# Transformer block with causal grouped attention and a top-four mixture of experts

A Trainium2 kernel in raw Bass, and a series of changes to it. Each change is traced through the code, then its result is given.

The kernel handles 1024 tokens: it normalises them, projects keys and the first batch's queries, routes each token to four of sixteen experts and runs a shared expert on all of them. Afterwards it walks four batches of causal attention, and beside each head group the engines work through slots of 128 gathered expert rows. The sync queue brings expert weights into the two places of `wraw`. The scalar, vector and Pool engines split them into high and low parts in `wsplit`, and the tensor engine multiplies into PSUM banks. Every order between engines and DMAs is made by hand with counting semaphores: `w_ready`, `w_high` and `w_low` follow the weights, `shared_done` and `stored` the shared expert's output, and `y_sb` and `y_out` the routed rows.

## The inputs

The reference program's inputs, by name, type and shape:

~~~text
L0_attn_x: float32 [4, 256, 512]
L0_attn_Wq: float32 [512, 512]
L0_attn_Wkv: float32 [512, 256]
L0_attn_Wo: float32 [512, 512]
L0_attn_bo: float32 [512]
L0_ffn_gate_w: float32 [16, 512]
L0_ffn_bias: float32 [16]
L0_ffn_Wg: float32 [16, 256, 512]
L0_ffn_Wu: float32 [16, 256, 512]
L0_ffn_Wd: float32 [16, 512, 256]
L0_ffn_Sg: float32 [256, 512]
L0_ffn_Su: float32 [256, 512]
L0_ffn_Sd: float32 [512, 256]
~~~

## The kernel

This version passes the check below. Parts that the changes do not touch are left out, as marked.

~~~python
from contextlib import ExitStack
import concourse.bass as bass
from concourse import mybir
F32 = mybir.dt.float32
F32R = mybir.dt.float32r
BF16 = mybir.dt.bfloat16
F16 = mybir.dt.float16
I32 = mybir.dt.int32
ALU = mybir.AluOpType
ACT = mybir.ActivationFunctionType
AX = mybir.AxisListType
P = 128
B, T, D = 4, 256, 512
NTOK = B * T
NT = NTOK // P
KD = D // P
H, G = 32, 8
HD = D // H
REP = H // G
QT = T // P
NE, TOPK, FI = 16, 4, 256
FK = FI // P
NSLOT = (TOPK * NTOK + (NE - TOPK) + NE * (P - 1)) // P
BESIDE = ((0, 1), (2,), (3,), (4, 5), (6,), (7, 8), (9,), (10, 11))
SPS = sum(len(s) for s in BESIDE)
assert B * SPS == NSLOT + 1 and SPS % 2 == 0
NCOL = 1 + NSLOT
WCOLS = KD * 2 * FI + FK * D
GUC = KD * 2 * FI
PARTS = (slice(0, GUC), slice(GUC, WCOLS))
HALVES = (slice(0, GUC // 2), slice(GUC // 2, GUC))
STEPS = HALVES + PARTS[1:]
VG = G * HD + NE
QROWS = 3 * HD
VCOL = 3 * HD + 1
QF = H * HD // P
SCALE = HD ** -0.5
BIG = 1.0e30
EPS = 1e-5
class Steps:
    def __init__(self, eng, sem):
        self.eng, self.sem, self.n = eng, sem, 0
    def did(self, instruction):
        instruction.then_inc(self.sem, 1)
        self.n += 1
    def wait(self):
        self.eng.wait_ge(self.sem, self.n)
def block_program(nc, x, wqk, wvg, wo, bo, ebias, wexp, out):
    table = nc.dram_tensor("slot_table", [P, NCOL * 2], F32, kind="Internal").ap()
    xn_rows = nc.dram_tensor("xn_rows", [NTOK + P, D], F32, kind="Internal").ap()
    q_parts = nc.dram_tensor("q_parts", [QF * P, 2, T], F32, kind="Internal").ap()
    k_parts = nc.dram_tensor("k_parts", [P, 2, NTOK], F32, kind="Internal").ap()
    ctx = ExitStack()
    with ctx:
        def sb(name, shape, dt):
            return ctx.enter_context(nc.sbuf_tensor(name, shape, dt))
        def sem(name):
            return ctx.enter_context(nc.semaphore(name))
# ... lines 59 to 122 left out
        psum = ctx.enter_context(nc.psum_tensor("psum", [P, 8, 512], F32))
        def bank(i, cols=512):
            return psum[:, i, 0:cols]
        def sems(names):
            return [sem(n) for n in names.split()]
        (const_ready, sqrt_in, sqrt_done, dve_step, pool_step, xn_ready, xnT_ps, xnT_sb, xn_stored, vg_ps, vg_done,
         rexp_done, mask_ready, ranks_ps, slots_known, pair_ready, table_zero, scattered, table_back,
         v_ready) = sems(
            "const_ready sqrt_in sqrt_done dve_step pool_step xn_ready xnT_ps xnT_sb xn_stored vg_ps vg_done "
            "rexp_done mask_ready ranks_ps slots_known pair_ready table_zero scattered table_back v_ready")
        (xt_ps, xt_high, xt_sb, gu_ps, th_done, z_done, zt_ps, zt_high, zt_sb, dn_ps, y_sb, shared_done,
         xs_high, xs_low, ws_high, ws_low, *w_ready_high_low) = sems(
            "xt_ps xt_high xt_sb gu_ps th_done z_done zt_ps zt_high zt_sb dn_ps y_sb shared_done "
            "xs_high xs_low ws_high ws_low gu_ready down_ready gu_high down_high gu_low down_low")
        w_ready, w_high, w_low = (w_ready_high_low[i:i + 2] for i in (0, 2, 4))
        (proj_ps, hi_done, lo_done, ones_set, max_ps, negm_done, nmT_ps, nmT_sb, nm_in, st_ps, exp_done, masked,
         hi16_done, lo16_done, pv_ps, csum_done, ctx_done, ct_ps, ct_sb, wo_ps, att_sb, att_out, k_out, stored) = sems(
            "proj_ps hi_done lo_done ones_set max_ps negm_done nmT_ps nmT_sb nm_in st_ps exp_done masked "
            "hi16_done lo16_done pv_ps csum_done ctx_done ct_ps ct_sb wo_ps att_sb att_out k_out stored")
        wvg_in, wqk_in, wo_in, small_in = sems("wvg_in wqk_in wo_in small_in")
        x_in = [sem(f"x_in{i}") for i in range(4)]
        we_in = [[sem(f"{part}_in{i}") for i in range(2)] for part in ("gu", "down")]
        base_in = [sem(f"base_in{i}") for i in range(2)]
        xg_in = [sem(f"xg_in{i}") for i in range(2)]
        y_out = [sem(f"y_out{i}") for i in range(2)]
        parts_out = [sem(f"parts_out{i}") for i in range(QF)]
        packed = [sem(f"packed{i}") for i in range(2)]
        def arrivals(e):
            return e // 2 + 1 + e % 2
        HALF_PACK = 6 * 16
        U1 = NT + 1
        GU, XT, DN, PV = 5, 6, 7, 4
        WO = (PV, 3)
        block = ctx.enter_context(nc.Block())
        def pack_half(eng, half, b):
            for row, (kpart, qpart) in enumerate(((0, 0), (1, 0), (0, 1))):
                base = 64 * half + HD * row
                eng.dma_start(k_pack[base:base + HD, :, :].rearrange("r c t -> r (c t)").bitcast(F32),
                              k_parts[2 * HD * b + half * HD:2 * HD * b + (half + 1) * HD, kpart, :]).then_inc(packed[half], 16)
                eng.dma_start(q_pack[base:base + HD, :, :].bitcast(F32),
                              q_parts[half * T:(half + 1) * T, qpart, :].rearrange("(h r) t -> r h t", r=HD)
                              ).then_inc(packed[half], 16)
        @block.sync
        def _(sp):
# ... lines 167 to 173 left out
            def load_base(t):
                sp.dma_start(base[:, t % 2, :], x[t * P:(t + 1) * P, :]).then_inc(base_in[t % 2], 16)
            for part, cols in enumerate(PARTS):
                sp.dma_start(wraw[:, 1, cols], wexp[NE, :, cols]).then_inc(we_in[part][1], 16)
            for t in range(NT):
                sp.wait_ge(xn_ready, t + 1)
                sp.dma_start(xn_rows[t * P:(t + 1) * P, :], xn[:, t, :]).then_inc(xn_stored, 16)
            load_base(0)
            load_base(1)
            for c in range(B):
                sp.wait_ge(lo_done, c + 1)
                sp.dma_start(k_parts[:, :, c * T:(c + 1) * T], stage[:, :, c, :].bitcast(F32)).then_inc(k_out, 16)
            for f in range(QF):
                sp.wait_ge(lo_done, B + f + 1)
                sp.dma_start(q_parts[f * P:(f + 1) * P], stage[:, :, f, :].bitcast(F32)).then_inc(parts_out[f], 16)
            for part, cols in enumerate(PARTS):
                sp.dma_start(wraw[:, 0, cols], wexp[0, :, cols]).then_inc(we_in[part][0], 16)
            sp.wait_ge(k_out, 16 * B)
            sp.wait_ge(ones_set, 1)
            for half in range(2):
                for f in (2 * half, 2 * half + 1):
                    sp.wait_ge(parts_out[f], 16)
                pack_half(sp, half, 0)
            sp.dma_start(wo_sb[:, :, :], wo).then_inc(wo_in, 16)
            for part in range(2):
                sp.wait_ge(we_in[part][0], 16)
                sp.sem_inc(w_ready[part], 1)
            sp.wait_ge(ws_low, len(STEPS))
            for part, cols in enumerate(PARTS):
                sp.dma_start(wraw[:, 1, cols], wexp[1, :, cols]).then_inc(we_in[part][1], 16)
            for t in range(NT):
                sp.wait_ge(shared_done, t + 1)
                sp.dma_start(out[t * P:(t + 1) * P, :], base[:, t % 2, :]).then_inc(stored, 16)
                if t + 2 < NT:
                    sp.wait_ge(stored, 16 * (t + 1))
                    load_base(t + 2)
                if t == NT - 3:
                    sp.wait_ge(scattered, 16 * NT * TOPK)
                    sp.dma_start(tab[:, :, :].rearrange("p s c -> p (s c)"), table).then_inc(table_back, 16)
            def announce(part, e):
                sp.wait_ge(we_in[part][e % 2], 16 * arrivals(e))
                sp.sem_inc(w_ready[part], 1)
            def load(part, e):
                sp.wait_ge(w_low[part], (2 - part) * (e - 1))
                sp.dma_start(wraw[:, e % 2, PARTS[part]], wexp[e, :, PARTS[part]]).then_inc(we_in[part][e % 2], 16)
            announce(0, 1)
            for e in range(2, NE):
                load(0, e)
                if e > 2:
                    announce(1, e - 2)
                announce(0, e)
                if e > 2:
                    load(1, e - 1)
            announce(1, NE - 2)
            load(1, NE - 1)
            announce(1, NE - 1)
        @block.gpsimd
        def _(pool):
            own = Steps(pool, pool_step)
            pool.sem_inc(exp_done, 1)
            own.did(nc.gpsimd.memset(ident[:, :], 0.0))
            own.wait()
            own.did(nc.gpsimd.affine_select(out=ident[:, :], in_=ident[:, :], compare_op=ALU.not_equal, fill=1.0, base=0,
                                            pattern=[[-1, P]], channel_multiplier=1))
            own.wait()
            pool.sem_inc(const_ready, 1)
            own.did(nc.gpsimd.memset(ident_b[:, :], 0.0))
            own.did(nc.gpsimd.memset(mask_b[:, :], 0.0))
            own.did(nc.gpsimd.memset(before_b[:, :], 1.0))
            own.did(nc.gpsimd.memset(tab[:, :, 1], 0.0))
            own.did(nc.gpsimd.iota(tab[:, :, 0].bitcast(I32), pattern=[[0, NCOL]], base=NTOK, channel_multiplier=1))
            own.did(nc.gpsimd.memset(ones_b[:, :], 1.0))
            own.did(nc.gpsimd.memset(ones_f[:, :], 1.0))
            own.wait()
            own.did(nc.gpsimd.affine_select(out=ident_b[:, :], in_=ident_b[:, :], compare_op=ALU.not_equal, fill=1.0,
                                            base=0, pattern=[[-1, P]], channel_multiplier=1))
            own.did(nc.gpsimd.affine_select(out=mask_b[:, :], in_=mask_b[:, :], compare_op=ALU.is_ge, fill=-BIG, base=0,
                                            pattern=[[-1, P]], channel_multiplier=1))
            own.did(nc.gpsimd.affine_select(out=before_b[:, :], in_=before_b[:, :], compare_op=ALU.is_gt, fill=0.0, base=0,
# ... lines 253 to 259 left out
            pool.sem_inc(const_ready, 1)
            pool.dma_start(table, tab[:, :, :].rearrange("p s c -> p (s c)")).then_inc(table_zero, 16)
            pool.wait_ge(small_in, 32)
            half_rows = NTOK + P // 2
            pool.dma_start(out[NTOK:half_rows, :], bo_sb[0:P // 2, :]).then_inc(y_out[0], 16)
            pool.dma_start(out[half_rows:NTOK + P, :], bo_sb[P // 2:P, :]).then_inc(y_out[1], 16)
            pool.dma_start(xn_rows[NTOK:NTOK + P, :], bo_sb[:, :]).then_inc(att_out, 16)
            pool.wait_ge(table_zero, 16)
            pool.wait_ge(pair_ready, 1)
            for j in range(NT):
                for k in range(TOPK):
                    nc.gpsimd.indirect_dma_start(
                        out=table.rearrange("p (s c) -> (p s) c", c=2),
                        out_offset=bass.IndirectOffsetOnAxis(ap=tpos_i[:, 3, j, k:k + 1], axis=0),
                        in_=pair[:, j, k, :], in_offset=None).then_inc(scattered, 16)
            pool.wait_ge(table_back, 16)
            pool.wait_ge(xn_stored, 16 * NT)
            def rows_of(s):
                return bass.IndirectOffsetOnAxis(ap=tab[:, s + 1, 0:1].bitcast(I32), axis=0)
            def gather(s, par, free):
                if free is not None:
                    pool.wait_ge(xt_ps, free)
                nc.gpsimd.indirect_dma_start(out=xg[:, par, :], out_offset=None, in_=xn_rows,
                                             in_offset=rows_of(s)).then_inc(xg_in[par], 16)
            def causal(b, g):
                pool.wait_ge(exp_done, G * b + g + 2)
                first = pexp[:, g % 2, 0:1024].rearrange("p (r q) -> p r q", r=REP)[:, :, 0:P]
                second = pexp[:, g % 2, 1024:1536].rearrange("p (r q) -> p r q", r=REP)
                for block_ in (first, second):
                    nc.gpsimd.affine_select(out=block_, in_=block_, compare_op=ALU.is_ge, fill=0.0, base=0,
                                            pattern=[[0, REP], [1, P]], channel_multiplier=-1).then_inc(masked, 1)
            def add_rows(b, j):
                s, par = SPS * b + (j - 1), 1 - j % 2
                pool.wait_ge(y_sb, s + 3)
                pool.wait_ge(y_out[1 - par], 8 * SPS * b + 16 * ((j + 1) // 2 + 1))
                if j == 0:
                    pool.wait_ge(att_out, 16 * b + 16)
                nc.gpsimd.indirect_dma_start(out=out, out_offset=rows_of(s), in_=ysb[:, par, :], in_offset=None,
                                             compute_op=ALU.add).then_inc(y_out[par], 16)
            def down_low(place, number):
                pool.wait_ge(w_high[1], number)
                nc.gpsimd.tensor_tensor(wsplit[:, place, 1, PARTS[1]], wraw[:, place, PARTS[1]],
                                        wsplit[:, place, 0, PARTS[1]].bitcast(F32), ALU.subtract).then_inc(w_low[1], 1)
            def down_low_of(s):
                number = pool.value_load(where[0:1, 2, s + 1:s + 2], min_val=0, max_val=NE)
                with pool.If(number > 0):
                    place = pool.value_load(where[0:1, 0, s + 1:s + 2], min_val=0, max_val=1)
                    down_low(bass.ds(place, 1), number)
                pool.end_ifs()
            def add_attention(b):
                pool.wait_ge(att_sb, QT * b + (QT + 1))
                pool.wait_ge(y_out[0], 8 * SPS * b + (8 * SPS + 16))
                pool.dma_start(out[T * b:T * (b + 1), :].rearrange("(t p) d -> p t d", p=P), att[:, :, :],
                               accum_op=ALU.add).then_inc(att_out, 16)
            def sequence(b, last):
                for g in range(G):
                    causal(b, g)
                    for j in BESIDE[g]:
                        if not (last and j + 3 >= SPS - 1):
                            gather(SPS * b + (j + 3), 1 - j % 2, SPS * b + (j + 2))
                        if not (last and j == SPS - 1):
                            down_low_of(SPS * b + j)
                        add_rows(b, j)
                add_attention(b)
            gather(0, 0, None)
            gather(1, 1, None)
            gather(2, 0, 1)
            down_low(0, 1)
            pool.wait_ge(att_out, 16)
            pool.wait_ge(stored, 16 * NT)
            for b in range(B):
                sequence(b, b == B - 1)
            pool.wait_ge(att_out, 16 * B + 16)
        @block.scalar
        def _(act):
            S = nc.scalar.activation
            act.sem_inc(y_sb, 1)
            act.sem_inc(w_high[0], 1)
            act.wait_ge(sqrt_in, 1)
            S(sm[:, 1, :], sm[:, 0, :], ACT.Sqrt).then_inc(sqrt_done, 1)
            for t in range(NT):
                act.wait_ge(xnT_ps, t + 1)
                S(xT[:, :, t * P:(t + 1) * P], bank(t % 2).rearrange("p (k n) -> p k n", k=KD),
                  ACT.Copy).then_inc(xnT_sb, 1)
            for t in range(NT):
# ... lines 345 to 349 left out
            def high_part(n, f, src):
                act.wait_ge(proj_ps, n + 1)
                S(stage[:, 0, f, :], src, ACT.Copy).then_inc(hi_done, 1)
            for n in range(B + QF):
                if n == B:
                    act.wait_ge(we_in[0][1], 16)
                    act.wait_ge(we_in[1][1], 16)
                    for cols in STEPS:
                        S(wsplit[:, 0, 0, cols], wraw[:, 1, cols], ACT.Copy).then_inc(ws_high, 1)
                    act.wait_ge(k_out, 16 * B)
                high_part(n, n % QF, bank(n % 4, T))
            def tanh(n, par):
                act.wait_ge(gu_ps, n + 1 - (n >= U1) if isinstance(n, int) else n)
                if not isinstance(n, int) or n >= 2:
                    act.wait_ge(z_done, n - 1)
                S(th[:, par, :], bank(GU, FI), ACT.Tanh, scale=0.5).then_inc(th_done, 1)
            def z_high(n, par, source=DN):
                act.wait_ge(zt_ps, n + 1)
                S(zT[:, par, 0, :, :], bank(source, FI).rearrange("p (k n) -> p k n", k=FK),
                  ACT.Copy).then_inc(zt_high, 1)
            def x_high(s, par):
                act.wait_ge(xt_ps, s + 1)
                S(xgT[:, par, 0, :, :], bank(XT).rearrange("p (k n) -> p k n", k=KD), ACT.Copy).then_inc(xt_high, 1)
            def weights_high(place, number, cols, part):
                act.wait_ge(w_ready[part], number)
                S(wsplit[:, place, 0, cols], wraw[:, place, cols], ACT.Copy).then_inc(w_high[part], 1)
            def slot_parts(s, par, more):
                if not more:
# ... lines 378 to 390 left out
            def down_high(s):
                number = act.value_load(where[0:1, 2, s + 1:s + 2], min_val=0, max_val=NE)
                with act.If(number > 0):
                    place = act.value_load(where[0:1, 0, s + 1:s + 2], min_val=0, max_val=1)
                    weights_high(bass.ds(place, 1), number, PARTS[1], 1)
                act.end_ifs()
            def y_evac(b, j):
                s, par = SPS * b + (j - 1), 1 - j % 2
                act.wait_ge(dn_ps, s + (U1 + 1))
                act.wait_ge(y_out[par], 8 * SPS * b + 16 * (j // 2 + 1))
                S(ysb[:, par, :], bank(DN), ACT.Copy, scale=tab[:, s + 1, 1:2]).then_inc(y_sb, 1)
            def xs_high_part(n):
                S(xgT[:, n % 2, 0, :, :], xT[:, :, n * P:(n + 1) * P], ACT.Copy).then_inc(xs_high, 1)
# ... lines 404 to 412 left out
            def minus_maxima(idx, half):
                act.wait_ge(nmT_ps, idx + 1)
                S(negmT[:, :], psum[0:QT * H // 2, 3, 0:P], ACT.Copy).then_inc(nmT_sb, 1)
                act.wait_ge(nmT_sb, idx + 1)
                for qt in range(QT):
                    act.dma_start(q_pack[64 * half + QROWS:64 * half + QROWS + 1, :, qt * P:(qt + 1) * P].bitcast(F32),
                                  negmT[qt * H // 2:(qt + 1) * H // 2, :].bitcast(F32)).then_inc(nm_in, 16)
            minus_maxima(0, 0)
            for i, cols in enumerate(STEPS):
                if i == 2:
                    act.wait_ge(dn_ps, NT)
                weights_high(0, 1, cols, i // 2)
            x_high(0, 0)
            act.wait_ge(slots_known, 1)
            act.wait_ge(v_ready, 1)
            act.wait_ge(table_back, 16)
            def numerators(b, g):
                act.wait_ge(st_ps, G * b + g + 1)
                act.wait_ge(lo16_done, G * b + g + 1)
                S(pexp[:, g % 2, :], psum[:, 0:3, :].rearrange("p a n -> p (a n)"), ACT.Exp,
                  scale=SCALE).then_inc(exp_done, 1)
            def high16(b, g):
                act.wait_ge(masked, 2 * (G * b + g + 1))
                act.wait_ge(pv_ps, G * b + g + 1)
                S(phi[:, g % 2, :], pexp[:, g % 2, :], ACT.Copy).then_inc(hi16_done, 1)
            def context_evac(b):
                for qt in range(QT):
                    act.wait_ge(ct_ps, QT * b + qt + 1)
                    S(ctxT[:, qt, :, :], bank(qt).rearrange("p (k n) -> p k n", k=KD), ACT.Copy).then_inc(ct_sb, 1)
            def sequence(b, last):
                for g in range(G):
                    if g == 4 and not last:
                        for f in (0, 1):
                            act.wait_ge(parts_out[f], 16 * b + 32)
                        pack_half(act, 0, b + 1)
                    numerators(b, g)
                    if g < QF and not last:
                        high_part(QF * b + (B + QF + g), g, bank(3, T))
                    for j in BESIDE[g]:
                        s = SPS * b + j
                        slot_parts(s, 1 - j % 2, not (last and j + 1 >= SPS - 1))
                        if j == BESIDE[g][-1] and (g == 3 or g == 7 and not last):
                            minus_maxima(2 * b + (g // 4 + 1), 1 - g // 4)
                        if not (last and j == SPS - 1):
                            tanh(s + U1, j % 2)
                        if j == BESIDE[g][0]:
                            high16(b, g)
                        if j == BESIDE[g][0] and g < QF and not last:
                            act.wait_ge(lo_done, QF * b + (B + QF + g + 1))
                            act.dma_start(q_parts[g * P:(g + 1) * P], stage[:, :, g, :].bitcast(F32)).then_inc(parts_out[g], 16)
                        if not (last and j == SPS - 1):
                            down_high(s)
                        y_evac(b, j)
                if not last:
                    for f in range(QF):
                        act.wait_ge(parts_out[f], 16 * b + 32)
                context_evac(b)
                if not last:
                    pack_half(act, 1, b + 1)
# ... lines 472 to 474 left out
        def _(dve):
            own = Steps(dve, dve_step)
            V = nc.vector
            def op(ins):
                own.did(ins)
                own.wait()
# ... lines 481 to 492 left out
            own.wait()
            V.tensor_scalar(sm[:, 0, :], mv[:, :, 1], EPS, None, ALU.add).then_inc(sqrt_in, 1)
            dve.wait_ge(sqrt_done, 1)
            op(V.reciprocal(sm[:, 2, :], sm[:, 1, :]))
# ... lines 497 to 503 left out
            def over_experts(a):
                return a.rearrange("p (t a) -> p t a", a=1).broadcast_to([P, NT, NE])
# ... lines 506 to 516 left out
            def low_part(n, f, src):
                dve.wait_ge(hi_done, n + 1)
                V.tensor_tensor(stage[:, 1, f, :], src, stage[:, 0, f, :].bitcast(F32), ALU.subtract).then_inc(lo_done, 1)
# ... lines 520 to 545 left out
            def per_choice(a):
                return a.rearrange("p t (a e) -> p t a e", a=1).broadcast_to([P, NT, TOPK, NE])
# ... lines 548 to 553 left out
            def ws_low_part(i):
                dve.wait_ge(ws_high, i + 1)
                V.tensor_tensor(wsplit[:, 0, 1, STEPS[i]], wraw[:, 1, STEPS[i]], wsplit[:, 0, 0, STEPS[i]].bitcast(F32),
                                ALU.subtract).then_inc(ws_low, 1)
# ... lines 558 to 563 left out
            def xs_low_part(n):
                dve.wait_ge(xs_high, n + 1)
                V.tensor_tensor(xgT[:, n % 2, 1, :, :], xT[:, :, n * P:(n + 1) * P],
                                xgT[:, n % 2, 0, :, :].bitcast(F32), ALU.subtract).then_inc(xs_low, 1)
# ... lines 568 to 589 left out
            op(V.tensor_scalar(tpos_i[:, 2], tpos_i[:, 1], float(NCOL), None, ALU.mult))
            V.tensor_tensor(tpos_i[:, 3], tpos_i[:, 2], tpos_i[:, 0], ALU.add).then_inc(pair_ready, 1)
            def slot_experts():
                by_slot = [P, NCOL, NE]
                op(V.tensor_tensor(scmp[:, :, :], siota[:, :].rearrange("p (s a) -> p s a", a=1).broadcast_to(by_slot),
                                   ecount[:, 3, :].rearrange("p (a e) -> p a e", a=1).broadcast_to(by_slot), ALU.is_ge))
                op(V.tensor_reduce(sexp[:, 0, :], scmp[:, :, :], AX.X, ALU.add))
                op(V.tensor_scalar(sexp[:, 1, :], sexp[:, 0, :], float(NE - 1), None, ALU.min))
                op(V.tensor_copy(sexp_i[:, 0, :], sexp[:, 1, :]))
                own.did(V.tensor_scalar(where[:, 0, :], sexp_i[:, 0, :], 1, None, ALU.bitwise_and))
                own.did(V.tensor_scalar(where[:, 1, :], sexp_i[:, 0, :], 1.0, None, ALU.add))
                own.did(V.memset(sexp_i[:, 1, 0:1], 0))
                op(V.tensor_tensor(sexp_i[:, 1, 1:NCOL], sexp_i[:, 0, 1:NCOL], sexp_i[:, 0, 0:NCOL - 1], ALU.subtract))
                V.tensor_tensor(where[:, 2, :], where[:, 1, :], sexp_i[:, 1, :], ALU.mult).then_inc(slots_known, 1)
# ... lines 604 to 606 left out
            def split_value(c):
                if c < 2:
                    op(V.tensor_copy(vp[c], val if c == 0 else res[c - 1]))
                    op(V.tensor_tensor(res[c], val if c == 0 else res[c - 1], vp[c], ALU.subtract))
                else:
                    V.tensor_copy(vp[c], res[c - 1]).then_inc(v_ready, 1)
            def gated(n, par):
                dve.wait_ge(th_done, n + 1 - (n >= U1) if isinstance(n, int) else n)
                if not isinstance(n, int) or n:
                    dve.wait_ge(z_done, n)
                own.did(V.scalar_tensor_tensor(out=zh[:, :], in0=th[:, par, :], scalar=1.0, in1=bank(GU, FI),
                                               op0=ALU.add, op1=ALU.mult))
                own.wait()
                if not isinstance(n, int) or n >= 2:
                    dve.wait_ge(zt_ps, n - 1)
                V.scalar_tensor_tensor(out=zz[:, par, :], in0=zh[:, :], scalar=0.5, in1=psum[:, GU, FI:2 * FI],
                                       op0=ALU.mult, op1=ALU.mult).then_inc(z_done, 1)
            def shared_out(n):
                dve.wait_ge(dn_ps, n + 1)
                dve.wait_ge(base_in[n % 2], 16 * (n // 2 + 1))
                V.tensor_tensor(base[:, n % 2, :], base[:, n % 2, :], bank(DN), ALU.add).then_inc(shared_done, 1)
            def z_low(n, par, source=DN):
                dve.wait_ge(zt_high, n + 1)
                V.tensor_tensor(zT[:, par, 1, :, :], bank(source, FI).rearrange("p (k n) -> p k n", k=FK),
                                zT[:, par, 0, :, :].bitcast(F32), ALU.subtract).then_inc(zt_sb, 1)
            def maxima(m, g):
                for qt in range(QT):
                    dve.wait_ge(max_ps, QT * m + qt + 1)
                    s_ = psum[:, 2 * qt:2 * qt + 2, :].rearrange("p a (r n) -> p (a r) n", r=2)[:, :, 0:(qt + 1) * P]
                    V.tensor_reduce(negm[:, g // 4, qt, REP * (g % 4):REP * (g % 4) + REP], s_, AX.X, ALU.max,
                                    negate=True).then_inc(negm_done, 1)
            for n in range(NT):
                if n:
                    z_low(n - 1, (n - 1) % 2, XT)
                gated(n, n % 2)
                if n + 2 < NT:
                    xs_low_part(n + 2)
                if n:
                    shared_out(n - 1)
                if n == 0:
                    slot_experts()
                if n % 2:
                    maxima(n // 2, n // 2)
                elif n < 6:
                    split_value(n // 2)
            z_low(NT - 1, 1, XT)
            shared_out(NT - 1)
            dve.wait_ge(stored, 16 * NT)
            dve.wait_ge(zt_ps, NT)
            dve.wait_ge(z_done, NT)
            V.memset(zz[:, 1, :], 0.0).then_inc(z_done, 1)
            def x_low(s, par):
                dve.wait_ge(xt_high, s + 1)
                V.tensor_tensor(xgT[:, par, 1, :, :], bank(XT).rearrange("p (k n) -> p k n", k=KD),
                                xgT[:, par, 0, :, :].bitcast(F32), ALU.subtract).then_inc(xt_sb, 1)
            def gu_low(place, number, half):
                dve.wait_ge(w_high[0], 2 * number + half)
                V.tensor_tensor(wsplit[:, place, 1, HALVES[half]], wraw[:, place, HALVES[half]],
                                wsplit[:, place, 0, HALVES[half]].bitcast(F32), ALU.subtract).then_inc(w_low[0], 1)
            def slot_parts(s, par, more):
                if not more:
                    z_low(s + (U1 - 1), par)
                    return
# ... lines 670 to 680 left out
            def low16(b, g):
                dve.wait_ge(hi16_done, G * b + g + 1)
                V.tensor_tensor(plo[:, g % 2, :], pexp[:, g % 2, :], phi[:, g % 2, :], ALU.subtract).then_inc(lo16_done, 1)
            def context(b, g):
                i = G * b + g
                dve.wait_ge(pv_ps, i + 3)
                sums = bank(PV, QT * REP * VCOL).rearrange("p (c n) -> p c n", c=QT * REP)
                own.did(V.reciprocal(den[:, :], sums[:, :, VCOL - 1]))
                V.tensor_reduce(csum[:, :, :], sums[:, :, 0:3 * HD].rearrange("p c (j d) -> p c d j", j=3), AX.X,
                                ALU.add).then_inc(csum_done, 1)
                own.wait()
                dve.wait_ge(csum_done, i + 2)
                V.tensor_tensor(ctxs[:, :, g * REP * HD:(g + 1) * REP * HD].rearrange("p a (r d) -> p a r d", r=REP),
                                csum[:, :, :].rearrange("p (a r) d -> p a r d", a=QT),
                                den[:, :].rearrange("p (a r c) -> p a r c", a=QT, c=1).broadcast_to([P, QT, REP, HD]),
                                ALU.mult).then_inc(ctx_done, 1)
                dve.wait_ge(ctx_done, i + 1)
            def attention_out(b):
                for qt in range(QT):
                    dve.wait_ge(wo_ps, QT * b + qt + 1)
                    if qt == 0:
                        dve.wait_ge(att_out, 16 * b + 16)
                    V.tensor_tensor(att[:, qt, :], bank(WO[qt]), bo_sb[:, :], ALU.add).then_inc(att_sb, 1)
            def sequence(b, last):
                for g in range(G):
                    if g < QF and not last:
                        low_part(QF * b + (B + QF + g), g, bank(3, T))
                    for j in BESIDE[g]:
                        s = SPS * b + j
                        slot_parts(s, 1 - j % 2, not (last and j + 1 >= SPS - 1))
                        if not (last and j == SPS - 1):
                            gated(s + U1, j % 2)
                        if j == BESIDE[g][0] and not (last and g >= 4):
                            maxima(G * b + (g + 4), (g + 4) % G)
                        if j == BESIDE[g][0]:
                            if g:
                                context(b, g - 1)
                            low16(b, g)
                    if g == G - 1:
                        context(b, g)
                attention_out(b)
# ... lines 722 to 727 left out
        def _(pe):
            MM, TR = nc.tensor.matmul, nc.tensor.transpose
# ... lines 730 to 747 left out
            def project(dst, first, col):
                for k in range(KD):
                    last = MM(dst, wqk_sb[:, k, col:col + P],
                              xT[:, k, first:first + T], start=k == 0, stop=k == KD - 1)
                last.then_inc(proj_ps, 1)
# ... lines 753 to 772 left out
            last.then_inc(ranks_ps, 1)
            def split_weights(place, part, c):
                if isinstance(place, int):
                    return wsplit[:, place, part, c:c + 512]
                return wsplit[:, bass.ds(place, 1), part, c:c + 512].rearrange("p a n -> p (a n)")
            def split_product(dst, lhs, place, first_col, tiles):
                products = [(k, a, w) for k in range(tiles) for a, w in ((0, 0), (0, 1), (1, 0))]
                for m, (k, a, w) in enumerate(products):
                    c = first_col + k * 512
                    last = MM(dst, lhs(a, k), split_weights(place, w, c),
                              start=m == 0, stop=m == len(products) - 1)
                return last
            def gate_up(par, place):
                split_product(bank(GU), lambda a, k: xgT[:, par, a, k, :], place, 0, KD).then_inc(gu_ps, 1)
            def z_transpose(n, par, to=DN):
                pe.wait_ge(z_done, n + 1)
                for k in range(FK):
                    last = TR(psum[:, to, k * P:(k + 1) * P], zz[:, par, k * P:(k + 1) * P], ident[:, :])
                last.then_inc(zt_ps, 1)
            def down(n, par, place):
                pe.wait_ge(zt_sb, n + 1)
                split_product(bank(DN), lambda a, k: zT[:, par, a, k, :], place, GUC, FK).then_inc(dn_ps, 1)
            def scores_for_max(b, m, g, lo_count=None):
                lo = 64 * (g // 4)
# ... lines 797 to 809 left out
            def maxima_transpose(steps, half):
                pe.wait_ge(negm_done, 2 * steps)
                TR(psum[0:QT * H // 2, 3, 0:P], negm[:, half, :, :].rearrange("p a h -> p (a h)"),
                   ident[:, :]).then_inc(nmT_ps, 1)
            pe.wait_ge(ws_low, 2)
            for n in range(NT):
# ... lines 816 to 826 left out
                if n:
                    pe.wait_ge(ws_low, 3)
                    if n >= 2:
                        pe.wait_ge(shared_done, n - 1)
                    down(n - 1, (n - 1) % 2, 0)
            maxima_transpose(4, 0)
            z_transpose(NT - 1, 1, XT)
            pe.wait_ge(shared_done, NT - 1)
            down(NT - 1, 1, 0)
            def scores(b, g, max_steps):
# ... lines 837 to 841 left out
                if g == 0:
                    pe.wait_ge(att_sb, QT * b + 1)
                rows = slice(lo, lo + QROWS + 1)
                for pr in range(2):
# ... lines 846 to 849 left out
            def weighted(b, g):
                i = G * b + g
                pe.wait_ge(lo16_done, i + 3)
                pe.wait_ge(csum_done, i + 1)
                for qt in range(QT):
                    for r in range(REP):
                        c = (qt * REP + r) * VCOL
                        parts = [(p_, kt) for kt in range(qt + 1) for p_ in (phi, plo)]
                        for m, (p_, kt) in enumerate(parts):
                            col = r * T + qt * P if kt == 0 else 2 * 512 + r * P
                            last = MM(psum[:, PV, c:c + VCOL], p_[:, g % 2, col:col + P],
                                      v_pack[:, QT * (g % B) + kt, 2 * b + g // B, 0:VCOL],
                                      start=m == 0, stop=m == len(parts) - 1, skip_group_check=True)
                last.then_inc(pv_ps, 1)
            def output_projection(b, nm_count):
                pe.wait_ge(ctx_done, G * (b + 1))
                pe.wait_ge(exp_done, G * (b + 1) + 1)
                for qt in range(QT):
                    for k in range(KD):
                        last = TR(psum[:, qt, k * P:(k + 1) * P], ctxs[:, qt, k * P:(k + 1) * P], ident[:, :])
                    last.then_inc(ct_ps, 1)
                pe.wait_ge(nmT_sb, nm_count)
                for qt in range(QT):
                    pe.wait_ge(ct_sb, QT * b + qt + 1)
                    for k in range(KD):
                        last = MM(bank(WO[qt]), ctxT[:, qt, k, :], wo_sb[:, k, :], start=k == 0, stop=k == KD - 1)
                    last.then_inc(wo_ps, 1)
            def rows_transpose(s, par, count):
                pe.wait_ge(xg_in[par], count)
                if not isinstance(s, int) or s:
                    pe.wait_ge(xt_sb, s)
                for k in range(KD):
                    last = TR(psum[:, XT, k * P:(k + 1) * P], xg[:, par, k * P:(k + 1) * P], ident[:, :])
                last.then_inc(xt_ps, 1)
            pe.wait_ge(slots_known, 1)
            rows_transpose(0, 0, 16)
            pe.wait_ge(wo_in, 16)
            pe.wait_ge(v_ready, 1)
            pe.wait_ge(shared_done, NT)
            def sequence(b, last):
                s0 = SPS * b
                def expert_of(s):
                    return (pe.value_load(where[0:1, 0, s + 1:s + 2], min_val=0, max_val=1),
                            pe.value_load(where[0:1, 1, s + 1:s + 2], min_val=1, max_val=NE))
                prev = expert_of(s0 - 1)
                for g in range(G):
                    scores(b, g, G * b + (min(g + 4, G) if last else g + 4))
                    if g < QF and not last:
                        project(bank(3, T), T * (b + 1), g * P)
                    for j in BESIDE[g]:
                        s, first = s0 + j, j == BESIDE[g][0]
                        real = not (last and j == SPS - 1)
                        if real:
                            place, number = expert_of(s)
                        if not (last and j + 1 >= SPS - 1):
                            rows_transpose(s + 1, 1 - j % 2, 8 * SPS * b + 16 * ((j + 1) // 2 + 1))
                        pe.wait_ge(y_sb, s + 1)
                        z_transpose(s + (U1 - 1), 1 - j % 2)
                        if j == BESIDE[g][-1] and (g == 3 or g == 7 and not last):
                            maxima_transpose(G * b + (g + 5), 1 - g // 4)
                        if real:
                            pe.wait_ge(w_low[0], 2 * number)
                            pe.wait_ge(xt_sb, s + 1)
                            gate_up(j % 2, place)
                        if first and not (last and g >= 4):
                            pe.wait_ge(exp_done, G * b + g + 2)
                            half = 1 - g // 4
                            if g % 4 == 0:
                                pe.wait_ge(packed[half], HALF_PACK * (b + 2 - half))
                            scores_for_max(b, G * b + (g + 4), (g + 4) % G,
                                           QF * b + (B + QF + g + 1) if g < QF and not last else None)
                        pe.wait_ge(w_low[1], prev[1])
                        down(s + (U1 - 1), 1 - j % 2, prev[0])
                        if first:
                            if g:
                                weighted(b, g - 1)
                        elif g == G - 1:
                            weighted(b, g)
                        if real:
                            prev = place, number
                output_projection(b, 2 * b + (2 if last else 3))
            for b in range(B):
                sequence(b, b == B - 1)
def kernel(**inputs):
# ... lines 934 to 937 left out
    def by_rows(w):
        return w.reshape(-1, P, w.shape[-1]).transpose(1, 0, 2)
# ... lines 940 to 958 left out
    args = [nc.dram_tensor(name, v.shape, mybir.dt.from_np(v.dtype), kind="ExternalInput").ap() for name, v in laid.items()]
    out = nc.dram_tensor("out", (NTOK + P, D), F32, kind="ExternalOutput").ap()
# ... lines 961 to 964 left out
~~~

## The check

Each version is built for the chip and then run in the instruction-level simulator with its race detector on. The run must end, and the outputs must be finite and agree with the reference within bounds. A version can fail by a data race (a PSUM bank conflict among them), a semaphore race, a deadlock, NaN or inf, wrong values, a read of memory that it has not written, or a refusal by the build. The simulator fills memory that was never written with NaN and refuses most reads of bytes that still belong to an earlier tile.

## Change 1, to the kernel above

~~~diff
--- before.py
+++ after.py
@@ -186,18 +186,14 @@
             for f in range(QF):
                 sp.wait_ge(lo_done, B + f + 1)
                 sp.dma_start(q_parts[f * P:(f + 1) * P], stage[:, :, f, :].bitcast(F32)).then_inc(parts_out[f], 16)
-            for part, cols in enumerate(PARTS):
-                sp.dma_start(wraw[:, 0, cols], wexp[0, :, cols]).then_inc(we_in[part][0], 16)
             sp.wait_ge(k_out, 16 * B)
             sp.wait_ge(ones_set, 1)
             for half in range(2):
                 for f in (2 * half, 2 * half + 1):
                     sp.wait_ge(parts_out[f], 16)
                 pack_half(sp, half, 0)
-            sp.dma_start(wo_sb[:, :, :], wo).then_inc(wo_in, 16)
-            for part in range(2):
-                sp.wait_ge(we_in[part][0], 16)
-                sp.sem_inc(w_ready[part], 1)
+            for part, cols in enumerate(PARTS):
+                sp.dma_start(wraw[:, 0, cols], wexp[0, :, cols]).then_inc(we_in[part][0], 16)
             sp.wait_ge(ws_low, len(STEPS))
             for part, cols in enumerate(PARTS):
                 sp.dma_start(wraw[:, 1, cols], wexp[1, :, cols]).then_inc(we_in[part][1], 16)
@@ -207,6 +203,9 @@
                 if t + 2 < NT:
                     sp.wait_ge(stored, 16 * (t + 1))
                     load_base(t + 2)
+                if t < 2:
+                    sp.wait_ge(we_in[t][0], 16)
+                    sp.sem_inc(w_ready[t], 1)
                 if t == NT - 3:
                     sp.wait_ge(scattered, 16 * NT * TOPK)
                     sp.dma_start(tab[:, :, :].rearrange("p s c -> p (s c)"), table).then_inc(table_back, 16)
@@ -216,6 +215,7 @@
             def load(part, e):
                 sp.wait_ge(w_low[part], (2 - part) * (e - 1))
                 sp.dma_start(wraw[:, e % 2, PARTS[part]], wexp[e, :, PARTS[part]]).then_inc(we_in[part][e % 2], 16)
+            sp.dma_start(wo_sb[:, :, :], wo).then_inc(wo_in, 16)
             announce(0, 1)
             for e in range(2, NE):
                 load(0, e)
@@ -883,7 +883,6 @@
                 last.then_inc(xt_ps, 1)
             pe.wait_ge(slots_known, 1)
             rows_transpose(0, 0, 16)
-            pe.wait_ge(wo_in, 16)
             pe.wait_ge(v_ready, 1)
             pe.wait_ge(shared_done, NT)
             def sequence(b, last):
~~~

The change issues expert 0's loads after `pack_half`, moves their `w_ready` increments into the output loop, issues the `wo_sb` load after that loop, and removes the tensor queue's wait on `wo_in`. Two things are to be checked: whether `w_ready` is raised without waiting on work that itself needs it, and whether `wo_sb` is known to have landed before `output_projection` reads it.

`w_ready[0]` and `w_ready[1]` are raised at `t` = 0 and 1, after `shared_done` at 1 and 2 and `we_in[t][0]` at 16. `shared_out(0)` and `shared_out(1)` need `down(0, ...)` and `down(1, ...)`, which use the shared expert's weights. The first wait on `w_ready`, in `weights_high(0, 1, cols, i // 2)`, follows `minus_maxima(0, 0)` and so stands behind the tensor queue's `maxima_transpose(4, 0)`, issued after both. There is no circle, and each expert still counts once.

The `wo_sb` load is queued ahead of `load(0, 2)`, and both span 128 partitions, hence 16 engines. By the Trainium skill's page "DMA: Bandwidth & Descriptors", an increment lands after its engine's earlier writes, so `we_in[0][0]` at 32 shows `wo_sb` landed. `announce(0, 2)` waits for that, and `announce(1, 1)` follows it, making `w_ready[1]` 2.

An expert gets a token at most once, so expert 0 fills at most 1024 / 128 = 8 slots. Expert 1's `down` comes by `j` = 9 of sequence 0, behind `w_low[1]` at 2 and before `output_projection(0)`.

Verdict: it passes the check.

Result: the version passed the check.

## Change 2, on top of change 1

~~~diff
--- before.py
+++ after.py
@@ -869,6 +869,8 @@
                         last = TR(psum[:, qt, k * P:(k + 1) * P], ctxs[:, qt, k * P:(k + 1) * P], ident[:, :])
                     last.then_inc(ct_ps, 1)
                 pe.wait_ge(nmT_sb, nm_count)
+                if b == 0:
+                    pe.wait_ge(wo_in, 16)
                 for qt in range(QT):
                     pe.wait_ge(ct_sb, QT * b + qt + 1)
                     for k in range(KD):
@@ -883,6 +885,7 @@
                 last.then_inc(xt_ps, 1)
             pe.wait_ge(slots_known, 1)
             rows_transpose(0, 0, 16)
+            pe.wait_ge(wo_in, 16)
             pe.wait_ge(v_ready, 1)
             pe.wait_ge(shared_done, NT)
             def sequence(b, last):
~~~

The change adds two tensor-queue waits for `wo_in` to reach 16, one before the attention sequences and one in `output_projection` when `b == 0`. Two things are to be checked: whether the sync queue can reach the `wo_sb` load without needing anything the tensor queue issues after the first wait, and whether every matmul that reads `wo_sb` follows a wait covering the whole load.

The `wo_sb` load follows the output loop, whose last trip waits for `shared_done` at 8. `shared_out(7)` needs `dn_ps` at 8: seven `down(n - 1, ...)` calls in the tensor queue's loop and `down(NT - 1, 1, 0)` after it, all ahead of the first new wait. The last `maxima` of the vector queue's token loop is done by then too, since `maxima_transpose(4, 0)` waits for `negm_done` at 8 before that final `down`. The loop's other waits are on DMAs: `stored`, `we_in[t][0]` at 16, and `scattered` at 512, whose scatters follow `pair_ready` from the vector queue. `rows_transpose(0, 0, 16)` stands before the new wait and needs a gather that waits for `table_back`, issued at `t` = 5, and for `xn_stored`, from stores issued before the loop. The sync queue thus reaches the load while the tensor queue waits.

The load adds 16 to `wo_in` on completion, so 16 means that the whole of `wo_sb` has landed. The tensor queue meets `pe.wait_ge(wo_in, 16)` before its first sequence, so the matmuls of all four `output_projection` calls come after it in the same queue. The wait under `b == 0` asks again for a count that never falls and passes at once.

Verdict: it passes the check.

Result: the version passed the check.

## Change 3, on top of change 2

~~~diff
--- before.py
+++ after.py
@@ -215,7 +215,6 @@
             def load(part, e):
                 sp.wait_ge(w_low[part], (2 - part) * (e - 1))
                 sp.dma_start(wraw[:, e % 2, PARTS[part]], wexp[e, :, PARTS[part]]).then_inc(we_in[part][e % 2], 16)
-            sp.dma_start(wo_sb[:, :, :], wo).then_inc(wo_in, 16)
             announce(0, 1)
             for e in range(2, NE):
                 load(0, e)
@@ -885,7 +884,6 @@
                 last.then_inc(xt_ps, 1)
             pe.wait_ge(slots_known, 1)
             rows_transpose(0, 0, 16)
-            pe.wait_ge(wo_in, 16)
             pe.wait_ge(v_ready, 1)
             pe.wait_ge(shared_done, NT)
             def sequence(b, last):
~~~

The change removes the sync queue's `wo_sb` load after the output loop and the tensor queue's wait on `wo_in` before the sequences, keeping the wait in `output_projection`. Two things are to be checked: whether some remaining instruction raises `wo_in` to 16 so that the kept wait can be met, and whether `wo_sb` is written before the matmuls of `output_projection` read it.

In the version it starts from, `sp.dma_start(wo_sb[:, :, :], wo).then_inc(wo_in, 16)` between the output loop and `announce(0, 1)` gives `wo_in` its 16. The diff deletes that line. The sync queue goes straight on to `announce` and `load`, which raise `w_ready` and `we_in`, and `wo_in` stays at 0.

The tensor queue runs the groups of sequence 0 without it. In `output_projection(0)` it passes `ctx_done` at 8 and `nmT_sb` at 3, then stops at `pe.wait_ge(wo_in, 16)`. The vector queue stops in `attention_out(0)`, needing `wo_ps` at 1 from matmuls behind that wait. The Pool queue stops in `add_attention(0)`, needing `att_sb` at 3 from the vector queue. The scalar queue stops in `numerators(1, 0)`, needing `st_ps` at 9 from `scores(1, 0)`. The sync queue stops in `load(0, e)`, needing `w_low[0]` from the vector queue's `gu_low`.

The same deleted line filled `wo_sb`, so the matmuls would read unwritten memory. They stand behind the wait on `wo_in`, so that read is never reached and all five queues stay parked.

Verdict: it deadlocks.

Result: the version deadlocked.

~~~text
DeadlockException: Deadlock detected!
simulate(): machine quiescent with 5 timeline(s) still parked — deadlock:
  The program has branches, so an instruction said to be still to come may never run.
  Core 0: PE is stuck at I-15185 (EventSemaphore, just before kernel.py:876): wo_in (Sem168) is 0 and must be >= 16. Nothing found on this core adds to it.
  Core 0: PL is stuck at I-1109 (EventSemaphore, just before kernel.py:311): att_sb (Sem162) is 1 and must be >= 3. DVE I-9809 (TensorTensor, kernel.py:702) would add 1, but comes 1 instruction after I-9808, where DVE is stuck; 7 more instructions would add to it.
[cut]
~~~
